# A change to a kernel

A Trainium2 kernel in raw Bass. Each change is traced through the code before it is run; then its result is given, and at the end why.

## The kernel

This version passes the check below. Parts that the changes do not touch are left out, as marked.

~~~python
from contextlib import ExitStack
import concourse.bass as bass
from concourse import mybir
F32 = mybir.dt.float32
U32 = mybir.dt.uint32
BF16 = mybir.dt.bfloat16
ALU = mybir.AluOpType
ACT = mybir.ActivationFunctionType
AX = mybir.AxisListType
B = 64
NP = 6
IMG = 36
TXT = 128
N = IMG + TXT
H = 128
HALF = N // 2
NH = 8
HD = H // NH
# ... lines 19 to 24 left out
SCALE = HD ** -0.5
# ... lines 26 to 33 left out
BLOCKS_MAX = (E + (CHOICES - 1) // 128 + 3) // 4 * 4
RING = 4
# ... lines 36 to 39 left out
def program(nc, x, txt, w_tok, b_tok, ln_g, ln_b, moves, ident_d, tri, rope, w_qk0, b_qk0, w_v0, b_v0,
            w_o0, w_qk1, one_row, w_v1, w_o1, g1, be1, g2, be2, w_r, w1, b1, w2, b2, out):
    with ExitStack() as ctx:
        def sb(name, shape, dt=F32):
            return ctx.enter_context(nc.sbuf_tensor(name, shape, dt))
        def sem(name):
            return ctx.enter_context(nc.semaphore(name))
# ... lines 47 to 49 left out
        choice_y = nc.dram_tensor("choice_y", [CHOICES, H], F32).ap()
        ps = ctx.enter_context(nc.psum_tensor("ps", [128, 8, 512], F32))
        ident = sb("ident", [128, 128])
        trif = sb("trif", [HALF, HALF])
        trib = sb("trib", [HALF, HALF], BF16)
        allb = sb("allb", [HALF, HALF], BF16)
        movem = sb("movem", [128, 4, 128])
        wtok = sb("wtok", [128, 6, 128])
        btok = sb("btok", [128, 1])
# ... lines 59 to 69 stand in the diff
        wv1 = sb("wv1", [128, 128])
        wo1 = sb("wo1", [128, 2, H])
        g1c = sb("g1c", [128, 1])
        be1c = sb("be1c", [128, 1])
        g2r = sb("g2r", [HALF, H])
        be2r = sb("be2r", [HALF, H])
        wr = sb("wr", [128, E])
        iota = sb("iota", [HALF, E])
        zeros = sb("zeros", [128, 2 * ROW])
        mhalf = sb("mhalf", [128, 8])
        b1c = sb("b1c", [128, E, FC])
        def two(name, shape, dt=F32):
            return [sb(f"{name}{p}", shape, dt) for p in range(2)]
        hin = two("hin", [HALF, 2, H])
        h1 = two("h1", [HALF, 2, H])
        xin = two("xin", [HALF, 2, H])
        xm = two("xm", [HALF, 2, H])
        xh = two("xh", [HALF, 2, H])
        xh2 = two("xh2", [HALF, 2, H])
        x2 = two("x2", [HALF, 2, 2, ROW])
        ln = range(3)
        stat = [two(f"stat{l}", [HALF, 2, 6]) for l in ln]
# ... lines 92 to 97 stand in the diff
        qk = two("qk", [128, 4, N])
        qkb = two("qkb", [128, 4, N], BF16)
        keys = two("keys", [128, 4, 2, N])
        qm = two("qm", [128, 2, N])
        mx = two("mx", [HALF, 2, NH * 32])
        va = two("va", [HALF, 2, NH, 32])
        big = two("big", [128, FC * CAP])
        pT = [b[0:HALF, :].rearrange("p (s h n) -> p s h n", s=2, h=NH) for b in big]
        cut = lambda b, o, n: big[b][:, o:o + n]
        ex = [cut(0, i * ROW, ROW) for i in range(RING)]
        eT = [cut(0, 516 + i * 128, 128) for i in range(2)]
        hT = [cut(0, 772 + i * F, F).rearrange("p (f c) -> p f c", f=FC) for i in range(2)]
        w1c = [k[:, :, :, :].rearrange("p j g n -> p (j g n)")[:, 0:F] for k in keys]
        count64 = cut(0, 1796, BLOCKS_MAX)
        ended = cut(0, 1796 + BLOCKS_MAX, BLOCKS_MAX)
        chunk = cut(0, 1796 + 2 * BLOCKS_MAX, BLOCKS_MAX)[0:1, :]
        ey = [cut(1, i * H, H) for i in range(RING)]
# ... lines 115 to 120 stand in the diff
        oT = two("oT", [128, 2, N])
        lg = two("lg", [HALF, 2, E])
        v8 = two("v8", [HALF, 2, 8])
        i8 = two("i8", [HALF, 2, 8], U32)
        dif = two("dif", [HALF, 2])
        e2 = two("e2", [HALF, 2])
        ix = two("ix", [HALF, 2, 2])
        oh = two("oh", [HALF, 2, 2, E], BF16)
        ohs = two("ohs", [HALF, 2, E], BF16)
        before = two("before", [HALF, 2, E])
# ... lines 131 to 139 left out
        store = sb("store", [128, 2 * B * H])
        resid = store[0:HALF, :].rearrange("p (t c) -> p t c", c=H)
        gate = sb("gate", [HALF, 2 * B * 2])
        with ExitStack() as early:
            def sa(name, shape):
                return early.enter_context(nc.sbuf_tensor(name, shape, F32))
# ... lines 146 to 156 left out
        spare = sb("spare", [128, 32 * H])
        wring = spare[:, :].rearrange("p (b w) -> p b w", b=RING)
        eu = [sb(f"eu{p}", [128, 1], U32) for p in range(RING)]
        number = [sb(f"number{p}", [128, 1]) for p in range(RING)]
        own = sb("own", [E, 2 * E])
        nblk = sb("nblk", [E, 4])
        ringw = sb("ringw", [E, 2])
        end_u = sb("end_u", [1, E], U32)
# ... lines 165 to 173 left out
        tables_step = sem("tables_step")
# ... lines 175 to 200 left out
        xT_ready = sems("xT_ready")
        qkv_ps = sems("qkv_ps")
        rope_step = sems("rope_step")
# ... lines 204 to 207 left out
        v_ready0 = sems("v_ready0")
        v_ready1 = sems("v_ready1")
# ... lines 210 to 249 left out
        ey_ready = sem("ey_ready")
        ey_out = [sem(f"ey_out{p}") for p in range(RING)]
        yl_in = [sem(f"yl_in{p}") for p in range(BUFS)]
        fin_step = sem("fin_step")
        fin_ready = sem("fin_ready")
        fin_out = [sem(f"fin_out{p}") for p in range(BUFS)]
        patch_consts = [
            (ident[:, :], ident_d), (movem[:, :, :], moves.rearrange("s p n -> p s n")),
            (wtok[:, :, :], w_tok.rearrange("(k p) n -> p k n", p=128)), (btok[:, :], b_tok),
# ... lines 259 to 266 stand in the diff
        ]
        def c1(n):
            return n + 1
        def c2(n, a):
            return n * 2 + (a + 1)
        def c4(n, a, s):
            return n * 4 + (2 * a + s + 1)
        def c8(n, a, s, half):
            return n * 8 + (4 * a + 2 * s + half + 1)
# ... lines 276 to 279 left out
        R = [ps[:, 4 * p:4 * p + 4, :] for p in range(2)]
        def bank(p, b, rows, c0, c1):
            return ps[0:rows, 4 * p + b, c0:c1]
        def schedule(eng, half, tail):
            last = B // 2 - 1
            def pair(n, more=True):
# ... lines 286 to 288 left out
                half((0, 0, n + 1), (1, 1, n), more)
# ... lines 290 to 334 left out
        def _(sp):
# ... lines 336 to 368 left out
            def load_weights(m, b):
                e = bass.ds(m * RING + b, 1)
                done = weights_in[b % 2]
                sp.dma_start(wring[:, b, 0:F], w1[e, :, :].rearrange("o h f -> (o h) f")).then_inc(done, 16)
                sp.dma_start(wring[:, b, F:2 * F].rearrange("p (f h) -> p f h", h=H),
                             w2[e, :, :].rearrange("o (q c) h -> (o q) c h", c=FC)).then_inc(done, 16)
                sp.dma_start(b2r[:, b, :], b2[e, :].broadcast_to([128, H])).then_inc(done, 16)
# ... lines 376 to 383 left out
            with sp.Fori(0, E // RING - 1) as m:
                for b in range(RING):
                    done = sp.value_load(end_u[0:1, bass.ds(m * RING + b, 1)], min_val=3, max_val=BLOCKS_MAX + 2)
                    sp.wait_ge(ey_ready, done)
# ... lines 388 to 403 left out
        def _(pe):
# ... lines 405 to 407 left out
            def patches(m, i):
                def turn_chunk(k):
# ... lines 410 to 414 left out
                    for j in range(NP):
                        ins = pe.transpose(ps[:, 6 * (k % 2) + j // 3, (j % 3) * ROWS:(j % 3 + 1) * ROWS],
# ... lines 417 to 420 left out
                for k in range(6):
# ... lines 422 to 426 left out
                    for g in range(2):
                        ins = pe.matmul(ps[:, 2 + g, 0:288], wtok[:, k, :], xT[k % 2][:, g, :],
                                        start=(k == 0), stop=(k == 5))
                ins.then_inc(emb_ps, 1)
            def tokens_of(m, i, more=True):
                pe.wait_ge(emb_sb, m * 2 + (i + 1) + 1)
                pe.wait_ge(tokT_sb, m * 2 + i + 1)
                for g in range(2):
                    for s, (di, dj) in enumerate([(0, 0), (0, 1), (0, -1), (1, 0), (-1, 0)]):
                        ins = pe.matmul(ps[:, 4 + g, 0:288], ident[:, :] if s == 0 else movem[:, s - 1, :],
                                        gpad[:, 8 * g:8 * g + 8, 1 + di:7 + di, 1 + dj:7 + dj],
                                        start=(s == 0), stop=(s == 4))
                ins.then_inc(tokT_ps, 1)
                pe.wait_ge(tokT_sb, m * 2 + (i + 1) + 1)
                pe.wait_ge(tok_sb, m * 2 + i + 1)
                for q in range(GRP // 2):
                    ins = pe.transpose(ps[0:2 * IMG, 6 + q // 4, (q % 4) * 128:(q % 4 + 1) * 128],
                                       tokT[:, q // 4, (q % 4) * 72:(q % 4 + 1) * 72], ident[:, :])
# ... lines 445 to 451 stand in the diff
                for t in range(2):
                    ins = pe.transpose(bank(p, b, 128, HALF * t, HALF * (t + 1)), src[:, t], ident[0:HALF, 0:HALF])
                ins.then_inc(done, 1)
            def scores(p, a, n, s, half):
                if s == 0:
                    pe.wait_ge(keys_ready[p], c2(n, a))
                    pe.wait_ge(qm_ready[p], c2(n, a))
                else:
                    pe.wait_ge(exp_done[p], c8(n, a, 0, half))
                for g in range(2):
                    for j in (2 * half, 2 * half + 1):
                        ins = pe.matmul(bank(p, j, HALF, g * N, (g + 1) * N), keys[p][:, j, g, s * HALF:(s + 1) * HALF],
                                        qm[p][:, g, :], start=True, stop=True)
                ins.then_inc(st_ps[p], 1)
            def project(p, a, n):
                pe.wait_ge(xT_ready[p], c2(n, a))
                if not first(n) and a == 1:
# ... lines 469 to 477 stand in the diff
                if not first(n):
# ... lines 479 to 485 stand in the diff
                    pe.wait_ge(max_done[p], c8(n, a, 0, i))
                elif i == 0:
                    pe.wait_ge(qkb_ready[p], c2(n, a))
                else:
                    pe.wait_ge((v_ready0, v_ready1)[a][p], c1(n))
                    if a == 1:
                        pe.wait_ge(qk_copied[p], n * 2 + 2)
                for g in range(2):
                    for j in (2 - 2 * i, 3 - 2 * i):
                        r = 32 * j
                        ins = pe.matmul(bank(p, j, HALF, g * N, (g + 1) * N),
                                        qkb[p][r:r + HD, g, s * HALF:(s + 1) * HALF],
                                        qkb[p][r:r + HD, 2 + g, :], start=True, stop=True)
                ins.then_inc(sm_ps[p], 1)
            def max_turn(p, a, n):
                pe.wait_ge(max_done[p], c8(n, a, 1, 1))
                for g in range(2):
                    for s in range(2):
                        ins = pe.transpose(bank(p, 0, 128, g * N + s * HALF, g * N + (s + 1) * HALF),
                                           mx[p][:, s, g * 128:(g + 1) * 128], ident[0:HALF, 0:HALF])
                ins.then_inc(mT_ps[p], 1)
            def weighted(p, a, n):
                pe.wait_ge(exp_done[p], c8(n, a, 1, 1))
                for g in range(2):
                    for s in range(2):
                        for j in range(4):
                            ins = pe.matmul(ps[32 * j:32 * j + 32, 4 * p, g * N:(g + 1) * N], va[p][:, s, 4 * g + j, :],
                                            pT[p][:, s, 2 * j + g, :], start=(s == 0), stop=(s == 1))
                ins.then_inc(o_ps[p], 1)
            def idle_products(p, count):
                for _ in range(count):
                    pe.matmul(bank(p, 3, 128, 0, 512), ident[:, :].bitcast(BF16)[:, 0:128],
                              zeros[:, :].bitcast(BF16)[:, 0:512], start=True, stop=True)
            def out_project(p, a, n):
                pe.wait_ge(oT_ready[p], c2(n, a))
                for t in range(2):
                    for g in range(2):
                        ins = pe.matmul(bank(p, 2, HALF, t * H, (t + 1) * H), oT[p][:, g, t * HALF:(t + 1) * HALF],
                                        (wo0 if a == 0 else wo1)[:, g, :], start=(g == 0), stop=(g == 1))
# ... lines 525 to 528 left out
            def logits(p, n):
                pe.wait_ge(x2T_ready[p], c1(n))
                for t in range(2):
                    ins = pe.matmul(bank(p, 1, HALF, t * E, (t + 1) * E), x2T[p][:, t * HALF:(t + 1) * HALF],
                                    wr[:, :], start=True, stop=True)
                ins.then_inc(lg_ps[p], 1)
            def counts(p, n):
                pe.wait_ge(ohs_ready[p], c1(n))
                o0, o1 = ohs[p][:, 0, :], ohs[p][:, 1, :]
                pe.matmul(bank(p, 1, HALF, 0, E), trib[:, :], o0, start=True, stop=True)
                pe.matmul(bank(p, 1, HALF, E, 2 * E), allb[:, :], o0, start=True, stop=False)
                pe.matmul(bank(p, 1, HALF, E, 2 * E), trib[:, :], o1, start=False, stop=True)
                pe.matmul(bank(p, 1, HALF, 2 * E, 3 * E), allb[:, :], o0, start=True, stop=False)
                pe.matmul(bank(p, 1, HALF, 2 * E, 3 * E), allb[:, :], o1, start=False, stop=True).then_inc(cnt_ps[p], 1)
            def half(light, heavy, more=True):
                lp, la, lnum = light
                if heavy:
                    hp, ha, hn = heavy
                    scores(hp, ha, hn, 0, 0)
                if la == 1:
                    out_project(lp, 0, lnum)
                    if heavy:
# ... lines 551 to 554 left out
                    if heavy:
# ... lines 556 to 560 left out
                    for s in range(2):
                        for i in range(2):
                            max_scores(lp, 1, lnum, s, i)
                            if heavy and s == 1:
                                idle_products(hp, 1 + 1 * i)
                        if heavy and s == 0:
                            weighted(hp, ha, hn)
                            idle_products(hp, 2)
                        if heavy and ha == 0 and not first(hn) and s == 0:
                            turn_rows(hp, hn - 1)
                else:
                    if more:
# ... lines 573 to 578 left out
                    if more:
                        project(lp, 0, lnum)
                        project_partners(lp, lnum)
                    if heavy:
                        scores(hp, ha, hn, 0, 1)
                        scores(hp, ha, hn, 1, 0)
                    if more:
                        for i in range(2):
                            max_scores(lp, 0, lnum, 0, i)
                    if heavy:
                        scores(hp, ha, hn, 1, 1)
                    if more:
                        for i in range(2):
                            max_scores(lp, 0, lnum, 1, i)
                    if heavy:
# ... lines 594 to 597 left out
                if heavy and ha == 0 and not first(hn) and la == 1:
                    logits(hp, hn - 1)
                if more:
                    max_turn(lp, la, lnum)
                    if heavy:
                        idle_products(hp, 2 if la == 1 else 1)
                if heavy and ha == 0 and not first(hn) and la == 0:
# ... lines 605 to 615 left out
            def block_tables():
                pe.wait_ge(table_step, 6)
                pe.matmul(ps[0:E, 6, 0:1], own[:, E:2 * E], nblk[:, 2:3], start=True, stop=True)
                pe.matmul(ps[0:1, 6, E:2 * E], nblk[:, 2:3], own[:, E:2 * E], start=True, stop=True).then_inc(table_ps, 1)
                pe.wait_ge(table_step, 8)
                pe.matmul(ps[0:1, 6, 0:BLOCKS_MAX], ringw[:, 0:1], ended[0:E, :], start=True, stop=True)
                pe.matmul(ps[0:1, 6, BLOCKS_MAX:2 * BLOCKS_MAX], ringw[:, 1:2], ended[0:E, :], start=True, stop=True)
                pe.matmul(ps[0:1, 7, 0:BLOCKS_MAX], nblk[:, 2:3], ended[0:E, :], start=True, stop=True).then_inc(table_ps, 1)
                pe.wait_ge(table_step, 13)
            block_tables()
            def turn_slots(m, p, look):
                pe.wait_ge(rows_in[p], m * 16 + 16)
                pe.wait_ge(eT_ready, m * 4 + p + 1)
                pe.transpose(ps[:, p % 2, 0:128], ex[p][:, 0:H], ident[:, :]).then_inc(eT_ps, 1)
            def first_product(m, p, look):
                pe.wait_ge(eT_ready, m * 4 + p + 3)
                for f in range(FC):
                    if not (first(m) and p == 0):
                        pe.wait_ge(gelu_done, m * 16 + (4 * p + f - 3) + 1)
                    pe.matmul(ps[:, 2 + f, 0:128], w1c[p % 2][:, f * 128:(f + 1) * 128], eT[p % 2][:, :], start=True, stop=True).then_inc(h_ps, 1)
            def second_product(m, p, b):
                pe.wait_ge(ey_ready, m * 4 + p + 1)
                for f in range(FC):
                    if f == 0:
                        pe.wait_ge(gelu_done, m * 16 + (4 * p + 4) + 1)
                    ins = pe.matmul(ps[:, 6 + p % 2, 0:128], hT[p % 2][:, f, :],
# ... lines 642 to 646 left out
        def _(act):
# ... lines 648 to 651 left out
            with act.Fori(0, 2) as it:
                for i in range(2):
                    act.wait_ge(emb_ps, it * 2 + (i + 1) + 1)
                    act.wait_ge(tokT_ps, it * 2 + i + 1)
                    for j in range(NP):
                        ins = act.activation(gpad[:, :, 1:7, 1 + j],
                                             ps[:, 2 + j // 3, (j % 3) * ROWS:(j % 3 + 1) * ROWS].rearrange("p (b i) -> p b i", i=NP),
                                             ACT.Identity)
                    ins.then_inc(emb_sb, 1)
                    part = CAP // (B // GRP)
                    act.dma_start(slots_x[0:SLOTS, :].rearrange("(e s) h -> e s h", e=E)[
                        :, bass.ds((it * 2 + i) * part, part), :].rearrange("e (s w) h -> e s (w h)", w=2),
                        zeros[0:E, None, :].broadcast_to([E, part // 2, 2 * ROW])).then_inc(slots_zeroed, 16)
                    act.wait_ge(tokT_ps, it * 2 + (i + 1) + 1)
                    act.wait_ge(tok_ps, it * 2 + i + 1)
                    act.activation(tokT[:, :, :], ps[:, 4:6, 0:288], ACT.Identity, bias=btok[:, 0:1]).then_inc(tokT_sb, 1)
            act.dma_start(slots_x[SLOTS:SLOTS + 128, :], zeros[:, 0:ROW]).then_inc(slots_zeroed, 16)
            act.dma_start(slots_x[0:SLOTS, :].rearrange("(e s) h -> e s h", e=E)[:, CAP:STRIDE, :].rearrange(
                "e (s w) h -> e s (w h)", w=2), zeros[0:E, None, :].broadcast_to([E, (STRIDE - CAP) // 2, 2 * ROW])
                ).then_inc(slots_zeroed, 16)
            act.wait_ge(consts_in, 16 * len(consts))
            def exponentials(p, a, n, s, half):
                act.wait_ge(st_ps[p], c8(n, a, s, half))
                act.activation(pT[p][:, s, 4 * half:4 * half + 4, :].rearrange("p (b g) n -> p b (g n)", b=2),
                               R[p][0:HALF, 2 * half:2 * half + 2, 0:2 * N], ACT.Exp, scale=SCALE).then_inc(exp_done[p], 1)
# ... lines 677 to 683 stand in the diff
            def copy_rows(p, n):
                act.wait_ge(x2T_ps[p], c1(n))
                act.activation(x2T[p][:, :], bank(p, 1, 128, 0, N), ACT.Identity).then_inc(x2T_ready[p], 1)
            def copy_logits(p, n):
# ... lines 688 to 693 stand in the diff
                ins.then_inc(keys_ready[p], 1)
            def half(light, heavy, more=True):
                lp, la, lnum = light
                if heavy:
                    hp, ha, hn = heavy
                    exponentials(hp, ha, hn, 0, 0)
                if la == 0 and more:
# ... lines 701 to 706 stand in the diff
                if heavy and la == 1:
                    exponentials(hp, ha, hn, 1, 1)
                if la == 1:
                    act.wait_ge(qkv_ps[lp], lnum * 3 + 3)
                    act.activation(qkb[lp][:, :, :].rearrange("p (b g) n -> p b (g n)", b=2), R[lp][:, 0:2, 0:2 * N],
                                   ACT.Identity).then_inc(qkb_ready[lp], 1)
# ... lines 713 to 721 stand in the diff
                    copy_rows(hp, hn - 1)
                if la == 1:
                    act.wait_ge(qk_copied[lp], lnum * 2 + 2)
                    spread_keys(lp, 1, lnum)
                    if lp == 1:
                        act.dma_start(choice_y.rearrange("(n q r) c -> n q r c", q=HALF, r=8)[bass.ds(lnum, 1)].rearrange(
                            "o q r c -> (o q) r c"), zeros[0:HALF, None, 0:H].broadcast_to([HALF, 8, H])
                        ).then_inc(choices_zeroed, 16)
                elif more:
                    act.wait_ge(qk_roped[lp], c1(lnum))
                    spread_keys(lp, 0, lnum)
                if heavy and ha == 0 and not first(hn) and la == 0:
                    copy_rows(hp, hn - 1)
                if heavy and ha == 0 and not first(hn):
# ... lines 736 to 755 left out
            def hidden(m, p, look):
                for f in range(FC):
# ... lines 758 to 760 left out
                    act.activation(hT[p % 2][:, f, :], ps[:, 2 + f, 0:128], ACT.Gelu_apprx_tanh,
# ... lines 762 to 777 left out
        def _(pool):
# ... lines 779 to 785 left out
            with pool.Fori(0, 4) as it:
                pool.wait_ge(tok_norm, it * 2 + 1)
                settled(pool)
                pool.tensor_scalar(tve[:, :], tmv[:, :, 1], EPS, None, ALU.add).then_inc(tok_step, 1)
# ... lines 790 to 793 left out
                g = lng[:, None, :].broadcast_to([2 * IMG, 8, H])
                b = lnb[:, None, :].broadcast_to([2 * IMG, 8, H])
                pool.tensor_tensor(tok2[:, :, :], tok[:, :, :], g, ALU.mult).then_inc(tok_step, 1)
                pool.wait_ge(tok_step, it * 4 + 3)
                pool.tensor_tensor(tok[:, :, :], tok2[:, :, :], b, ALU.add).then_inc(tok_step, 1)
# ... lines 799 to 804 left out
            def deviations(l, p, n):
                pool.wait_ge(stat_step[l][p], n * 2 + 2)
                settled(pool)
                pool.tensor_scalar(ve[l][p][:, :, 0], mv[l][p][:, :, 1], EPS, None, ALU.add).then_inc(ve_ready[l][p], 1)
# ... lines 809 to 812 left out
            def deviations_twice(p, n):
                pool.wait_ge(stat_step[1][p], n * 2 + 2)
                settled(pool)
                pool.tensor_scalar(ve[1][p][:, :, 1], mv[1][p][:, :, 1], 1.0 + EPS, EPS * EPS, ALU.mult, ALU.add
# ... lines 817 to 820 left out
            def normalize(l, p, n, src, out, done):
                pool.wait_ge(rs_ready[l][p], n * 2 + 2 if l == 1 else c1(n))
                settled(pool)
                for t in range(2):
                    ins = pool.tensor_scalar(out[p][:, t, :], src[p][:, t, :], mv[l][p][:, t, 0:1], rs[l][p][:, t, 0:1],
                                             ALU.subtract, ALU.mult)
                ins.then_inc(done[p], 1)
            def expert_rows(p, n):
                pool.wait_ge(h_ready[p], c2(n, 1))
                pool.tensor_tensor(resid[:, bass.ds(n * 4 + 2 * p, 2), :], h1[p][:, :, :], xm[p][:, :, :], ALU.add
# ... lines 831 to 834 left out
                pool.tensor_tensor(xh2[p][:, :, :], xh2[p][:, :, :], g2r[:, None, :].broadcast_to([HALF, 2, H]),
                                   ALU.mult).then_inc(xh2_step[p], 1)
# ... lines 837 to 839 left out
                pool.tensor_scalar(x2[p][:, :, :, H], x2[p][:, :, :, H], float(4 * N), None, ALU.add)
                pool.wait_ge(xh2_step[p], n * 2 + 2)
                pool.tensor_tensor(x2[p][:, :, :, 0:H], xh2[p][:, :, None, :].broadcast_to([HALF, 2, 2, H]),
                                   be2r[:, None, None, :].broadcast_to([HALF, 2, 2, H]), ALU.add).then_inc(x2_ready[p], 1)
# ... lines 844 to 852 left out
            def half(light, heavy, more=True):
                lp, la, lnum = light
                next_image = heavy and heavy[1] == 1 and not (isinstance(heavy[2], int) and heavy[2] == B // 2 - 1)
                if la == 1:
                    deviations_twice(lp, lnum)
                if next_image:
                    deviations(0, heavy[0], heavy[2] + 1)
                if la == 1:
                    deviations(1, lp, lnum)
                    normalize(1, lp, lnum, h1, xin, xin_ready)
                    if not first(lnum):
# ... lines 864 to 870 stand in the diff
                        expert_rows(lp, lnum - 1)
            def tail(n):
                expert_rows(1, n)
                pool.iota(count64[0:E, :], [[1, BLOCKS_MAX]], base=0, channel_multiplier=0,
                          allow_small_or_imprecise_dtypes=True).then_inc(iota_done, 1)
                for p in range(2):
                    scatter(p, n)
            for p in range(2):
                pool.iota(x2[p][:, :, :, H], [[2 * HALF, 2], [1, 2]], base=2 * N * p - 4 * N - int(BIG), channel_multiplier=2,
# ... lines 880 to 886 left out
            def write_rows(m, p):
# ... lines 888 to 890 left out
                pool.tensor_scalar(eu[p][:, :], number[p][:, :], BIG, None, ALU.add).then_inc(number_used, 1)
# ... lines 892 to 901 left out
        @block.vector
        def _(dve):
            for s in (patch_sb, tok_sb, patch_rows):
                dve.sem_inc(s, 1)
            for s in (eT_ready, ey_ready):
                dve.sem_inc(s, 2)
            dve.sem_inc(fin_ready, BUFS)
            dve.memset(zeros[:, :], 0.0)
            dve.memset(gpad[:, :, :, :], 0.0)
# ... lines 911 to 916 stand in the diff
                dve.memset(va[p][:, :, :, HD:32], 1.0)
            dve.memset(dif[0][:, :], 0.0).then_inc(memset_done, 1)
            def gather_patches(m, i):
                dve.wait_ge(xs_in[i], m * (16 * GRP) + 16 * GRP)
                dve.wait_ge(patch_ps, m * 12 + 6 * i + 1)
                for j in range(NP):
                    ins = dve.tensor_copy(xr[:, j, :].rearrange("p (c w) -> p c w", w=16),
                                          xs[i][:, :, :, 16 * j:16 * j + 16].rearrange("p c y w -> p (c y) w"))
                ins.then_inc(patch_rows, 1)
            def patches(m, i):
                for k in range(6):
# ... lines 928 to 931 left out
                    dve.tensor_copy(xT[k % 2][:, :, :], ps[:, b:b + 2, 0:288]).then_inc(patch_sb, 1)
            def tokens_of(m, i, more=True):
                dve.wait_ge(tok_ps, m * 2 + (i + 1) + 1)
                dve.wait_ge(tok_out, m * 32 + (16 * i + 16))
                dve.tensor_copy(tok[:, :, :].rearrange("p (g q) c -> p g (q c)", g=2), ps[0:2 * IMG, 6:8, :]
# ... lines 937 to 946 left out
                if more:
                    gather_patches(m + 1, i)
                dve.wait_ge(tok_step, m * 8 + (4 * i + 2))
                for q in range(8):
                    ins = dve.tensor_scalar(tok[:, q, :], tok[:, q, :], tmv[:, q, 0:1], trs[:, q:q + 1],
                                            ALU.subtract, ALU.mult)
                ins.then_inc(tok_norm, 1)
            gather_patches(0, 0)
            def first_patches(m, i):
                patches(m, i)
                if first(m) and i == 0:
                    gather_patches(0, 1)
# ... lines 959 to 970 stand in the diff
                    ins = dve.bn_stats(stat[l][p][:, t, :], src[p][:, t, :])
                ins.then_inc(stat_step[l][p], 1)
                dve.wait_ge(stat_step[l][p], n * 2 + 1)
                settled(dve)
                for t in range(2):
                    ins = dve.bn_aggr(mv[l][p][:, t, :], stat[l][p][:, t, :])
                ins.then_inc(stat_step[l][p], 1)
            def normalize(l, p, n, src, c, out, done):
                dve.wait_ge(rs_ready[l][p], n * 2 + 1 if l == 1 else c1(n))
                for t in range(2):
                    ins = dve.tensor_scalar(out[p][:, t, :], src[p][:, t, :], mv[l][p][:, t, 0:1], rs[l][p][:, t, c:c + 1],
                                            ALU.subtract, ALU.mult)
                ins.then_inc(done[p], 1)
            def add_residual(p, a, n):
# ... lines 985 to 990 left out
                dve.tensor_tensor((h1 if a == 0 else xm)[p][:, :, :],
                                  bank(p, 2, HALF, 0, 2 * H).rearrange("p (t c) -> p t c", t=2),
                                  (hin if a == 0 else xin)[p][:, :, :], ALU.add).then_inc(h_ready[p], 1)
                dve.wait_ge(h_ready[p], c2(n, a))
            def maxima(p, a, n, s, i):
                dve.wait_ge(sm_ps[p], c8(n, a, s, i))
                b = 2 - 2 * i
                dve.tensor_reduce(mx[p][:, s, :].rearrange("p (g j r) -> p j g r", g=2, j=4)[:, b:b + 2, :, HD],
                                  R[p][0:HALF, b:b + 2, 0:2 * N].rearrange("p b (g n) -> p b g n", g=2),
                                  AX.X, ALU.max, negate=True).then_inc(max_done[p], 1)
            def top_two(p, n):
# ... lines 1002 to 1010 left out
                dve.tensor_tensor(dif[p][:, :], v8[p][:, :, 1], v8[p][:, :, 0], ALU.subtract).then_inc(idx_ready[p], 1)
# ... lines 1012 to 1014 left out
                dve.tensor_tensor(oh[p][:, :, :, :].rearrange("p t k e -> p (t k) e"),
                                  iota[:, None, :].broadcast_to([HALF, 4, E]),
                                  ix[p][:, :, :].rearrange("p t k -> p (t k)")[:, :, None].broadcast_to([HALF, 4, E]),
                                  ALU.is_equal).then_inc(top_step[p], 1)
                dve.wait_ge(top_step[p], n * 3 + 3)
                dve.tensor_tensor(ohs[p][:, :, :], oh[p][:, :, 0, :], oh[p][:, :, 1, :], ALU.add).then_inc(ohs_ready[p], 1)
            def read_counts(p, n):
                dve.wait_ge(cnt_ps[p], c1(n))
                dve.wait_ge(taken_ready, n * 2 + (p + 1))
                dve.tensor_tensor(before[p][:, :, :], bank(p, 1, HALF, 0, 2 * E).rearrange("p (t e) -> p t e", t=2),
                                  taken[p][:, None, :].broadcast_to([HALF, 2, E]), ALU.add)
                dve.tensor_tensor(taken[1 - p][:, :], bank(p, 1, HALF, 2 * E, 3 * E), taken[p][:, :], ALU.add
# ... lines 1027 to 1029 left out
            def find_slots(p, n):
                dve.tensor_tensor(sel[p][:, :, :, :], before[p][:, :, None, :].broadcast_to([HALF, 2, 2, E]),
                                  oh[p][:, :, :, :], ALU.mult).then_inc(slot_step[p], 1)
                dve.wait_ge(slot_step[p], n * 7 + 1)
                dve.tensor_reduce(pos[p][:, :, :], sel[p][:, :, :, :], AX.X, ALU.add).then_inc(slot_step[p], 1)
# ... lines 1035 to 1038 left out
                dve.scalar_tensor_tensor(slf[p][:, :, :], ix[p][:, :, :], float(STRIDE), mnp[p][:, :, :], ALU.mult, ALU.add)
                dve.tensor_scalar(off[p][:, :, :], keep[p][:, :, :], -BIG, BIG, ALU.mult, ALU.add).then_inc(slot_step[p], 1)
# ... lines 1041 to 1043 left out
                dve.tensor_tensor(scu[p][:, :, :], slf[p][:, :, :], off[p][:, :, :], ALU.add).then_inc(scu_ready[p], 1)
                dve.wait_ge(e2_ready[p], c1(n))
                dve.tensor_scalar(gt[p][:, :, 1], e2[p][:, :], 1.0, None, ALU.add).then_inc(slot_step[p], 1)
# ... lines 1047 to 1049 left out
                dve.tensor_tensor(gt[p][:, :, 1], gt[p][:, :, 0], e2[p][:, :], ALU.mult).then_inc(slot_step[p], 1)
                dve.wait_ge(slot_step[p], n * 7 + 7)
                dve.tensor_tensor(gate[:, bass.ds(n * 8 + 4 * p, 4)], gt[p][:, :, :].rearrange("p t k -> p (t k)"),
                                  keep[p][:, :, :].rearrange("p t k -> p (t k)"), ALU.mult).then_inc(gate_done[p], 1)
            def denominators(p, a, n):
                dve.wait_ge(o_ps[p], c2(n, a))
                dve.transpose(sums[p][:, :, :].rearrange("p b c -> p (b c)"), bank(p, 0, 128, 0, 32 * BLOCKS)
                              ).then_inc(den_step[p], 1)
            def reciprocals(p, a, n):
                dve.wait_ge(den_step[p], n * 6 + (3 * a + 1))
                dve.reciprocal(inv[p][:, :], sums[p][:, :, HD]).then_inc(den_step[p], 1)
                dve.wait_ge(den_step[p], n * 6 + (3 * a + 2))
                dve.transpose(rc[p][:, :], inv[p][:, :, None].broadcast_to([128, BLOCKS, 32])).then_inc(den_step[p], 1)
            def look_at_image(p, n):
                dve.wait_ge(hin_in[p], n * 48 + 48)
                statistics(0, p, n, hin)
            def normalize_image(p, n):
                normalize(0, p, n, hin, 0, xh, xh_ready)
            def rotate(p, n):
                for m in range(2):
                    dve.wait_ge(qkv_ps[p], n * 3 + (m + 1))
                    dve.tensor_tensor(rt[p][:, 4 * m:4 * m + 4, :].rearrange("p (b g) n -> p b (g n)", b=2),
# ... lines 1072 to 1086 stand in the diff
                                  ALU.mult).then_inc(oT_ready[p], 1)
            def half(light, heavy, more=True):
                lp, la, lnum = light
                next_image = heavy and heavy[1] == 1 and not (isinstance(heavy[2], int) and heavy[2] == B // 2 - 1)
                if la == 1:
                    add_residual(lp, 0, lnum)
                    statistics(1, lp, lnum, h1)
                    normalize(1, lp, lnum, h1, 1, xh, xh_ready)
                    if not first(lnum):
                        read_counts(lp, lnum - 1)
                    if next_image:
                        look_at_image(heavy[0], heavy[2] + 1)
                    if not first(lnum):
                        find_slots(lp, lnum - 1)
                    if next_image:
                        normalize_image(heavy[0], heavy[2] + 1)
                else:
                    if next_image:
                        look_at_image(heavy[0], heavy[2] + 1)
                        normalize_image(heavy[0], heavy[2] + 1)
# ... lines 1107 to 1109 left out
                    if more:
                        rotate(lp, lnum)
                if more:
                    for s in range(2):
                        for i in range(2):
                            maxima(lp, la, lnum, s, i)
                if heavy:
                    denominators(*heavy)
                if more:
                    dve.wait_ge(mT_ps[lp], c2(lnum, la))
                    if la == 0:
                        dve.wait_ge(qk_roped[lp], c1(lnum))
                    dve.tensor_tensor(qm[lp][:, :, :], qk[lp][:, 0:2, :],
                                      bank(lp, 0, 128, 0, 2 * N).rearrange("p (g n) -> p g n", g=2), ALU.add
                                      ).then_inc(qm_ready[lp], 1)
                if heavy:
                    reciprocals(*heavy)
                    weighted_means(*heavy)
                if heavy and heavy[1] == 0 and not first(heavy[2]):
                    top_two(heavy[0], heavy[2] - 1)
# ... lines 1130 to 1143 left out
            def block_tables():
                dve.tensor_tensor(own[:, 0:E], taken[0][0:E, :], ident[0:E, 0:E], ALU.mult)
                dve.tensor_tensor(own[:, E:2 * E], trif[0:E, 0:E], ident[0:E, 0:E], ALU.add)
# ... lines 1147 to 1149 left out
                dve.tensor_reduce(nblk[:, 3:4], ident[0:E, RING - 1:E:RING], AX.X, ALU.add).then_inc(table_step, 1)
                dve.wait_ge(table_step, 1)
                dve.tensor_scalar(ringw[:, 1:2], nblk[:, 3:4], -float(RING), 1.0, ALU.mult, ALU.add)
                dve.tensor_reduce(nblk[:, 0:1], own[:, 0:E], AX.X, ALU.add).then_inc(table_step, 1)
                dve.wait_ge(table_step, 2)
                dve.tensor_scalar(nblk[:, 1:2], nblk[:, 0:1], 1.0 / 128, None, ALU.mult).then_inc(table_step, 1)
# ... lines 1156 to 1159 left out
                dve.tensor_reduce(nblk[:, 3:4], own[:, 0:STEPS - 1], AX.X, ALU.add).then_inc(table_step, 1)
                dve.wait_ge(table_step, 5)
                dve.tensor_scalar(nblk[:, 2:3], nblk[:, 3:4], 1.0, None, ALU.add).then_inc(table_step, 1)
                dve.wait_ge(table_ps, 1)
                dve.tensor_copy(nblk[:, 3:4], ps[0:E, 6, 0:1]).then_inc(table_step, 1)
                dve.tensor_scalar(end_u[:, :], ps[0:1, 6, E:2 * E], 2.0, None, ALU.add)
# ... lines 1166 to 1169 left out
                past, turn_of, begun = ps[0:1, 6, 0:BLOCKS_MAX], ps[0:1, 6, BLOCKS_MAX:2 * BLOCKS_MAX], ps[0:1, 7, 0:BLOCKS_MAX]
                at = lambda table, o: table[:, o:o + BLOCKS_MAX]
                dve.tensor_tensor(chunk, count64[0:1, :], begun, ALU.subtract).then_inc(table_step, 1)
                dve.tensor_scalar(at(expert_u, 3), past, float(E - 1), None, ALU.min)
                dve.tensor_scalar(at(wait_u, 2), past, 1.0, float(E), ALU.add, ALU.min)
# ... lines 1175 to 1177 left out
                dve.tensor_scalar(chunk, chunk, 128.0, float(LASTROW), ALU.mult, ALU.min).then_inc(table_step, 1)
                dve.wait_ge(table_step, 11)
                dve.scalar_tensor_tensor(chunk, past, float(STRIDE), chunk, ALU.mult, ALU.add).then_inc(table_step, 1)
# ... lines 1181 to 1183 left out
            def copy_slots(m, p, look):
# ... lines 1185 to 1190 left out
                dve.tensor_copy(eT[p % 2][:, :], ps[:, p % 2, 0:128]).then_inc(eT_ready, 1)
                dve.wait_ge(number_used, m * RING + (p + 1))
                dve.tensor_copy(number[p][:, :], ex[p][:, H:ROW]).then_inc(number_done, 1)
            def results(m, p, look):
                dve.wait_ge(ey_out[p], m * 16 + 16)
                dve.wait_ge(ey_ps, m * 4 + p + 2)
                dve.tensor_tensor(ey[p][:, :], ps[:, 6 + p % 2, 0:128],
                                  b2r[:, bass.ds(look[1], 1), :].rearrange("p o h -> p (o h)"), ALU.add).then_inc(ey_ready, 1)
# ... lines 1199 to 1206 left out
            with dve.Fori(0, B // 8) as it:
                for p in range(BUFS):
                    dve.wait_ge(yl_in[p], it * 32 + 32)
                    dve.wait_ge(fin_out[p], it * 32 + 32)
                    for t in range(4):
                        ins = dve.scalar_tensor_tensor(tmpd[p][:, t, :], yl[p][:, t, 0, :],
                                                       gate[:, bass.ds(it * 32 + (8 * p + 2 * t), 1)],
                                                       resid[:, bass.ds(it * 16 + (4 * p + t), 1), :].rearrange("p o c -> p (o c)"),
                                                       ALU.mult, ALU.add)
                    ins.then_inc(fin_step, 1)
                    dve.wait_ge(fin_step, it * BUFS + (p + 1))
                    for t in range(4):
                        ins = dve.scalar_tensor_tensor(fin[p][:, t, :], yl[p][:, t, 1, :],
                                                       gate[:, bass.ds(it * 32 + (8 * p + 2 * t + 1), 1)], tmpd[p][:, t, :],
                                                       ALU.mult, ALU.add)
                    ins.then_inc(fin_ready, 1)
def host_layout(i):
    import numpy as np
    f = {k: np.asarray(v) for k, v in i.items()}
    a = {"x": f["x"], "txt": f["txt"]}
    w = np.zeros((3, 16, 16, H), np.float32)
# ... lines 1228 to 1235 left out
    a["b_tok"] = np.concatenate([f["L0_tok_b_main"], f["L0_tok_b_sx"], f["L0_tok_b_sx"], f["L0_tok_b_sy"],
                                 f["L0_tok_b_sy"]])[:, None]
    a["ln_g"], a["ln_b"] = f["L0_tok_ln_g"][None], f["L0_tok_ln_b"][None]
    moves = np.zeros((4, H, H), np.float32)
# ... lines 1240 to 1242 left out
    a["moves"] = moves
    a["ident_d"] = np.eye(128, dtype=np.float32)
    before = np.triu(np.ones((HALF, HALF), np.float32), 1)
    a["tri"] = before
    freqs = np.float32(1.0) / np.float32(10000.0) ** (np.arange(0, HD, 2, dtype=np.float32) / np.float32(HD))
    ang = np.outer(np.arange(N, dtype=np.float32), freqs).astype(np.float32)
    cos, sin = np.cos(ang).T, np.sin(ang).T
    rope = np.zeros((128, 8, N), np.float32)
# ... lines 1251 to 1256 stand in the diff
        wt = wt.reshape(wt.shape[0], NH, HD)
        if other:
            wt = wt.reshape(-1, NH, HD // 2, 2)[..., ::-1].reshape(-1, NH, HD)
        o = np.zeros((wt.shape[0], NH, 32), np.float32)
        o[:, :, :HD] = wt
        return o.reshape(-1, 2, 128)
# ... lines 1263 to 1269 stand in the diff
    a["w_o0"] = heads_in(f["L0_attn_Wproj"].T)
    a["w_o0"][HD, 0] = f["L0_attn_bproj"]
    a["w_qk1"] = np.concatenate([heads(f["L0_ffn_wq"]), heads(f["L0_ffn_wk"])], 1)
    one = np.zeros((128, 1), np.float32)
    one[HD::32] = 1
    a["one_row"] = one
    a["w_v1"], a["w_o1"] = f["L0_ffn_wv"], heads_in(f["L0_ffn_wo"])
    a["g1"], a["be1"] = f["L0_ffn_ln1_g"][:, None], f["L0_ffn_ln1_b"][:, None]
# ... lines 1278 to 1280 left out
    return {k: np.ascontiguousarray(v) for k, v in a.items()}
_ORDER = ["x", "txt", "w_tok", "b_tok", "ln_g", "ln_b", "moves", "ident_d", "tri", "rope", "w_qk0", "b_qk0",
          "w_v0", "b_v0", "w_o0", "w_qk1", "one_row", "w_v1", "w_o1", "g1", "be1", "g2", "be2", "w_r", "w1", "b1",
# ... lines 1284 to 1296 left out
~~~

## The check

Each version is built for the chip and then run in the instruction-level simulator with its race detector on. The run must end, and the outputs must be finite and agree with the reference within bounds. A version can fail by a data race, a semaphore race, a deadlock, NaN or inf, wrong values, a read of memory that it has not written, or a refusal by the build. The simulator fills memory that was never written with NaN and refuses most reads of bytes that still belong to an earlier tile.

## Change 1, to the kernel above

~~~diff
--- before.py
+++ after.py
@@ -59,11 +59,8 @@
         lng = sb("lng", [2 * IMG, H])
         lnb = sb("lnb", [2 * IMG, H])
         ropet = sb("ropet", [128, 8, N])
-        bqk0 = sb("bqk0", [128, 8])
-        ropeb = sb("ropeb", [128, 4, N])
         wqk0 = sb("wqk0", [128, 8, 128])
         wv0 = sb("wv0", [128, 128])
-        bv0 = sb("bv0", [HALF, H])
         wo0 = sb("wo0", [128, 2, H])
         wqk1 = sb("wqk1", [128, 4, 128])
         onerow = sb("onerow", [128, 1])
@@ -92,6 +89,7 @@
         mv = [two(f"mv{l}", [HALF, 2, 2]) for l in ln]
         ve = [two(f"ve{l}", [HALF, 2, 2]) for l in ln]
         rs = [two(f"rs{l}", [HALF, 2, 2]) for l in ln]
+        imT = two("imT", [128, N])
         xhT = two("xhT", [128, N])
         x2T = two("x2T", [128, N])
         rt = two("rt", [128, 8, N])
@@ -115,6 +113,8 @@
         b2r = cut(1, RING * H, RING * H).rearrange("p (b h) -> p b h", h=H)
         tab = cut(1, 2 * RING * H, 5 * (BLOCKS_MAX + RING)).rearrange("p (t n) -> p t n", t=5)
         row_u, now_u, soon_u, expert_u, wait_u = (tab[0:1, t, :].bitcast(U32) for t in range(5))
+        lastqk = cut(0, 0, 8 * H)[0:H - 1, :].rearrange("p (g c) -> p g c", g=8)
+        lastv = cut(0, 8 * H, H)[0:H - 1, :]
         sums = two("sums", [128, BLOCKS, 32])
         inv = two("inv", [128, BLOCKS])
         rc = two("rc", [128, 32 * BLOCKS])
@@ -259,8 +259,10 @@
             (lng[:, :], ln_g.broadcast_to([2 * IMG, H])), (lnb[:, :], ln_b.broadcast_to([2 * IMG, H])),
         ]
         consts = [
-            (trif[:, :], tri), (ropet[:, :, :], rope), (bqk0[:, :], b_qk0),
-            (wqk0[:, :, :], w_qk0), (wv0[:, :], w_v0), (bv0[:, :], b_v0.broadcast_to([HALF, H])), (wo0[:, :, :], w_o0),
+            (trif[:, :], tri), (ropet[:, :, :], rope),
+            (wqk0[0:H - 1, :, :], w_qk0[0:H - 1]), (wqk0[H - 1:H, :, :], b_qk0),
+            (lastqk, w_qk0[H - 1:H].broadcast_to([H - 1, 8, H])), (wv0[0:H - 1, :], w_v0[0:H - 1]),
+            (wv0[H - 1:H, :], b_v0), (lastv, w_v0[H - 1:H].broadcast_to([H - 1, H])), (wo0[:, :, :], w_o0),
             (wqk1[:, :, :], w_qk1), (onerow[:, :], one_row), (wv1[:, :], w_v1),
             (wo1[:, :, :], w_o1), (g1c[:, :], g1), (be1c[:, :], be1), (g2r[:, :], g2.broadcast_to([HALF, H])),
             (be2r[:, :], be2.broadcast_to([HALF, H])), (wr[:, :], w_r), (b1c[:, :, :], b1),
@@ -445,7 +447,7 @@
                 ins.then_inc(tok_ps, 1)
             patch_order(pe, patches, tokens_of)
             pe.wait_ge(memset_done, 1)
-            pe.wait_ge(tables_step, 6)
+            pe.wait_ge(tables_step, 2)
             pe.wait_ge(consts_in, 16 * len(consts))
             pe.wait_ge(tok_sb, 4 + 1)
             def turn(p, b, src, done):
@@ -469,9 +471,9 @@
                     pe.wait_ge(cnt_read[p], c1(n - 1))
                 for g in range(4):
                     pe.matmul(bank(p, g // 2, 128, (g % 2) * N, (g % 2 + 1) * N), (wqk0 if a == 0 else wqk1)[:, g, :],
-                              xhT[p][:, :], start=True, stop=True)
+                              (imT if a == 0 else xhT)[p][:, :], start=True, stop=True)
                 for t in range(2):
-                    ins = pe.matmul(bank(p, t, HALF, 2 * N, 2 * N + H), xhT[p][:, t * HALF:(t + 1) * HALF],
+                    ins = pe.matmul(bank(p, t, HALF, 2 * N, 2 * N + H), (imT if a == 0 else xhT)[p][:, t * HALF:(t + 1) * HALF],
                                     (wv0 if a == 0 else wv1)[:, :], start=True, stop=True)
                 ins.then_inc(qkv_ps[p], 1)
             def project_partners(p, n):
@@ -479,7 +481,7 @@
                     pe.wait_ge(h_ready[p], c2(n - 1, 1))
                 for g in range(4, 8):
                     ins = pe.matmul(bank(p, g // 2, 128, (g % 2) * N, (g % 2 + 1) * N), wqk0[:, g, :],
-                                    xhT[p][:, :], start=True, stop=True)
+                                    imT[p][:, :], start=True, stop=True)
                 ins.then_inc(qkv_ps[p], 1)
             def max_scores(p, a, n, s, i):
                 if s == 1:
@@ -677,7 +679,7 @@
             def copy_turned(p, a, n):
                 act.wait_ge(xT_ps[p], c2(n, a))
                 if a == 0:
-                    act.activation(xhT[p][:, :], bank(p, 0, 128, 0, N), ACT.Identity).then_inc(xT_ready[p], 1)
+                    act.activation(imT[p][0:H - 1, :], bank(p, 0, H - 1, 0, N), ACT.Identity).then_inc(xT_ready[p], 1)
                 else:
                     act.activation(xhT[p][:, :], bank(p, 0, 128, 0, N), ACT.Identity, bias=be1c[:, 0:1],
                                    scale=g1c[:, 0:1]).then_inc(xT_ready[p], 1)
@@ -688,6 +690,10 @@
                 act.wait_ge(lg_ps[p], c1(n))
                 act.activation(lg[p][:, :, :], bank(p, 1, HALF, 0, 2 * E).rearrange("p (t e) -> p t e", t=2),
                                ACT.Identity).then_inc(lg_ready[p], 1)
+            def copy_values(p, done):
+                act.activation(va[p][:, :, :, 0:HD],
+                               ps[0:HALF, 4 * p:4 * p + 2, 2 * N:2 * N + H].rearrange("p t (h d) -> p t h d", d=HD),
+                               ACT.Identity).then_inc(done[p], 1)
             def spread_keys(p, a, n):
                 for j in range(4):
                     ins = act.activation(keys[p][32 * j:32 * j + 32, j, :, :], qk[p][32 * j:32 * j + 32, 2:4, :], ACT.Identity)
@@ -701,6 +707,10 @@
                     copy_turned(lp, 0, lnum)
                 if heavy:
                     exponentials(hp, ha, hn, 0, 1)
+                if la == 0 and more:
+                    act.wait_ge(rope_step[lp], lnum * 2 + 1)
+                    copy_values(lp, v_ready0)
+                if heavy:
                     exponentials(hp, ha, hn, 1, 0)
                 if la == 1:
                     copy_turned(lp, 1, lnum)
@@ -713,9 +723,7 @@
                     act.activation(qk[lp][:, 0:2, :], bank(lp, 0, 128, 0, 2 * N), ACT.Identity).then_inc(qk_copied[lp], 1)
                     act.activation(qk[lp][:, 2:4, :], bank(lp, 1, 128, 0, 2 * N), ACT.Identity, bias=onerow[:, 0:1]
                                    ).then_inc(qk_copied[lp], 1)
-                    act.activation(va[lp][:, :, :, 0:HD],
-                                   ps[0:HALF, 4 * lp:4 * lp + 2, 2 * N:2 * N + H].rearrange("p t (h d) -> p t h d", d=HD),
-                                   ACT.Identity).then_inc(v_ready1[lp], 1)
+                    copy_values(lp, v_ready1)
                 if heavy and la == 0:
                     exponentials(hp, ha, hn, 1, 1)
                 if heavy and ha == 0 and not first(hn) and la == 1:
@@ -864,7 +872,7 @@
                         scatter(lp, lnum - 1)
                 else:
                     if more:
-                        pool.wait_ge(rope_step[lp], lnum * 3 + 3)
+                        pool.wait_ge(rope_step[lp], lnum * 2 + 2)
                         pool.tensor_tensor(qk[lp][:, :, :], rt[lp][:, 0:4, :], rt[lp][:, 4:8, :], ALU.add
                                            ).then_inc(qk_roped[lp], 1)
                     if not first(lnum):
@@ -911,6 +919,7 @@
             dve.memset(allb[:, :], 1.0)
             dve.memset(taken[0][:, :], 0.0).then_inc(taken_ready, 1)
             for p in range(2):
+                dve.memset(imT[p][:, :], 1.0)
                 dve.memset(bank(p, 0, 128, 2 * N, 32 * BLOCKS), 1.0)
                 dve.memset(keys[p][:, :, :, :], 0.0)
                 dve.memset(mx[p][:, :, :], 0.0)
@@ -959,12 +968,8 @@
             patch_order(dve, first_patches, tokens_of)
             dve.wait_ge(consts_in, 16 * len(consts))
             dve.tensor_copy(trib[:, :], trif[:, :]).then_inc(tables_step, 1)
-            for g in range(4):
-                dve.tensor_scalar(ropeb[:, g, :], ropet[:, g, :], bqk0[:, g:g + 1], None, ALU.mult)
-                dve.tensor_scalar(rt[0][:, g, :], ropet[:, 4 + g, :], bqk0[:, 4 + g:5 + g], onerow[:, 0:1] if g >= 2 else 0.0,
-                                  ALU.mult, ALU.add).then_inc(tables_step, 1)
-            dve.wait_ge(tables_step, 5)
-            dve.tensor_tensor(ropeb[:, :, :], ropeb[:, :, :], rt[0][:, 0:4, :], ALU.add).then_inc(tables_step, 1)
+            dve.tensor_tensor(wqk0[0:H - 1, :, :], wqk0[0:H - 1, :, :], lastqk, ALU.subtract)
+            dve.tensor_tensor(wv0[0:H - 1, :], wv0[0:H - 1, :], lastv, ALU.subtract).then_inc(tables_step, 1)
             dve.wait_ge(iota_done, 1)
             def statistics(l, p, n, src):
                 for t in range(2):
@@ -1072,15 +1077,8 @@
                                       R[p][:, 2 * m:2 * m + 2, 0:2 * N],
                                       ropet[:, 4 * m:4 * m + 4, :].rearrange("p (b g) n -> p b (g n)", b=2), ALU.mult
                                       ).then_inc(rope_step[p], 1)
-                    if m == 0:
-                        dve.wait_ge(rope_step[p], n * 3 + 1)
-                        dve.tensor_tensor(rt[p][:, 0:4, :], rt[p][:, 0:4, :], ropeb[:, :, :], ALU.add).then_inc(rope_step[p], 1)
-                dve.wait_ge(rope_step[p], n * 3 + 3)
+                dve.wait_ge(rope_step[p], n * 2 + 2)
                 dve.tensor_tensor(qkb[p][:, :, :], rt[p][:, 0:4, :], rt[p][:, 4:8, :], ALU.add).then_inc(qkb_ready[p], 1)
-                dve.tensor_tensor(va[p][:, :, :, 0:HD],
-                                  ps[0:HALF, 4 * p:4 * p + 2, 2 * N:2 * N + H].rearrange("p t (h d) -> p t h d", d=HD),
-                                  bv0[:, :].rearrange("p (h d) -> p h d", d=HD)[:, None, :, :].broadcast_to([HALF, 2, NH, HD]),
-                                  ALU.add).then_inc(v_ready0[p], 1)
             def weighted_means(p, a, n):
                 dve.wait_ge(den_step[p], n * 6 + (3 * a + 3))
                 dve.tensor_tensor(oT[p][:, :, :].rearrange("p g n -> p (g n)"), bank(p, 0, 128, 0, 2 * N), rc[p][:, 0:2 * N],
@@ -1251,6 +1249,7 @@
     for j in range(4):
         for d in range(HD):
             rope[32 * j + d, 0:4] = cos[d // 2]
+            rope[32 * j + HD, 0:4] = 1
             rope[32 * j + d, 4:8] = sin[d // 2] if d % 2 else -sin[d // 2]
     a["rope"] = rope
     def heads(wt, other=False):
@@ -1263,7 +1262,8 @@
     wq, wk, wv = (f["L0_attn_Wqkv"][n * H:(n + 1) * H].T for n in range(3))
     bq, bk, bv = (f["L0_attn_bqkv"][n * H:(n + 1) * H] for n in range(3))
     a["w_qk0"] = np.concatenate([heads(wq), heads(wk), heads(wq, True), heads(wk, True)], 1)
-    a["b_qk0"] = np.concatenate([heads(bq[None]), heads(bk[None]), heads(bq[None], True), heads(bk[None], True)], 1)[0].T
+    a["b_qk0"] = np.concatenate([heads(bq[None]), heads(bk[None]), heads(bq[None], True), heads(bk[None], True)], 1)
+    a["b_qk0"][0, 2:4, HD::32] = 1
     a["w_v0"], a["b_v0"] = wv, bv[None]
     def heads_in(wt):
         return heads(wt.T).transpose(2, 1, 0)
~~~

### Trace

1. Hunks in order.
- `bqk0`, `ropeb`, `bv0` leave SBUF.
- `imT` = two [128, 164] F32 tiles.
- `lastqk`, `lastv` are views of `big[0]`, columns 0..1023 and 1024..1151, partitions 0..126.
- `consts`: `wqk0`/`wv0` rows 0..126 from the weights, row 127 from the biases, plus two broadcast loads of the last weight row.
- PE waits `tables_step` 2 instead of 6.
- `project` with a = 0 and `project_partners` read `imT`.
- ACT `copy_turned` with a = 0 writes `imT[p][0:H - 1, :]`.
- New ACT `copy_values`; in `half` with la = 0 it follows a wait on `rope_step`, and the la = 1 copy uses it too.
- Pool waits `rope_step` at `lnum * 2 + 2`.
- DVE memsets `imT` to 1.
- DVE startup: two subtracts replace the rope bias table.
- `rotate` loses the bias add and the value copy.
- Host: rope row 32j+HD set to 1, `b_qk0` kept as [1, 8, 128] with ones in groups 2:4.

2. Arithmetic. Is dropping feature 127 valid? With a = 0 the rows are `xh`, written by `normalize_image` as (x - mean) * rs, with no gain in the copy. The 128 features of a token therefore sum to zero, so x127 = -(x0 + ... + x126). The sum over k of W[k] x[k] becomes the sum over k < 127 of (W[k] - W[127]) x[k]. The subtracts make exactly those rows, and row 127, holding the bias, meets the constant 1. Rounding is fp32 size. The source of the a = 0 transpose is in a left-out line; `xh` with `xh_ready` is the only printed candidate.

3. The ones column. The old table added 1 at key rows through `onerow` for g >= 2. Now `a["b_qk0"][0, 2:4, HD::32] = 1` sets columns 16, 48, 80, 112 of both key groups, and `rope[32 * j + HD, 0:4] = 1` lets them through. Query columns there have zero weight and zero bias, so 1 * 0 = 0. Rope 4:8 at that row stays 0. The result is 1 for keys and 0 for queries, as before. Swapped groups get swapped biases through `heads(..., True)`, so rotation acts on q + b, which equals the old `ropeb` sum.

4. Shapes. `heads(bq[None])` gives [1, 2, 128]; four joined on axis 1 give [1, 8, 128], which fits `wqk0[H - 1:H, :, :]`. `lastqk` is [127, 8, 128] against `broadcast_to([H - 1, 8, H])`. `lastv` is [127, 128]. Partition 127 alone is a DMA destination, not an engine start. The Trainium skill has a 127-partition DMA land on one engine; its few hundred descriptors are far below 65,535. A repeated source is allowed. How the DRAM inputs get their shapes is left out.

5. Does `big[0]` hold something else at that time? Printed users are `pT[0]` (exponentials), `ex`, `eT`, `hT` and the tables, all later. `exponentials` waits `st_ps`, which needs PE past `tables_step` 2, which comes after the second subtract. The first subtract precedes it in DVE's strict FIFO. Thus the scratch is read before it is overwritten. The loads themselves are covered by `dve.wait_ge(consts_in, 16 * len(consts))`, whose count grows with the list.

6. `tables_step`: trib copy 1, `wv0` subtract 2. PE waits 2, and reads `wqk0`, `wv0`, `trib` only later. The removed wait at 5 guarded `ropeb` and `rt[0]`, both gone. The subtracts take inputs starting at partition 0 and have identical input and output patterns, so quadrants agree and in-place use is element on element. Nothing reads their results on DVE.

7. `imT`, first writer. The memset covers all 128 partitions before `memset_done`; PE waits that before any turn; ACT writes rows 0..126 after `xT_ps`. Row 127 is never written again, so PE reads 1. For the next image, ACT's overwrite follows `xT_ps`, whose transpose stands after both `imT` products on PE; matmuls complete in order, per the Trainium skill's TensorE page. The write is ordered after the old reads.

8. `rope_step` count. Per image: m = 0 gives 2n+1, m = 1 gives 2n+2. Image 0: 1, 2; image 1: 3, 4; image 31: 63, 64. Waits: ACT 2n+1, DVE and Pool 2n+2. All increments come from DVE in order, so no wait can be met by another one. Pool's sum reads both halves of `rt` after 2n+2. Could a left-out line still use the factor 3? None is printed.

9. PSUM conflict between ACT and DVE. `copy_values` reads banks 4p, 4p+1, columns 328..455. `rotate` m = 0 reads the same banks, columns 0..327. The Trainium skill makes any two engines on one bank and quadrant a collision even for reads. ACT waits `lnum * 2 + 1`, raised by the m = 0 multiply on completion, so they are apart. The m = 1 multiply, running beside ACT, reads R[p][:, 2:4], banks 2 and 3. That wait also implies `qkv_ps` 3n+1, so the value products have landed.

10. PE next. `max_scores` s = 0, i = 0 writes banks 2, 3 after `qkb_ready`, which follows m = 1. With i = 1 it writes banks 0, 1 after `v_ready0` c1(n), now raised by ACT's read of them. DVE `maxima` i = 0 reads banks 2, 3. No overlap remains.

11. `va`. Its old reader is `weighted(p, 1, n-1)`, in an earlier half on PE; `project(p, 0, n)` comes after it, and `rope_step` follows its `qkv_ps`. The new reader, `weighted(p, 0, n)`, is behind `max_scores`' wait for `v_ready0`. Columns HD:32 stay 1 from the memset. Both hold.

12. Deadlock, middle trip, light (0,0,n+1), heavy (1,1,n). ACT: exp(0,0), copy_turned, exp(0,1), wait rope, copy, exp(1,0). PE: scores(0,0), project (needs copy_turned), partners, scores(0,1), scores(1,0) (needs exp(0,0)), max_scores i = 0 (needs DVE), i = 1 (needs the copy), scores(1,1) (needs exp(0,1)). ACT's exp(0,1) needs only scores(0,1), issued before any wait on ACT's copy. DVE reaches m = 0 after the image statistics, whose `rs_ready` depends on Pool `deviations`; the ACT half up to the copy is printed in full and has no part in it. Pool calls `deviations` before its `rope_step` wait. No cycle is visible; DVE lines 1107 to 1109 are left out.

13. Ends. First trip, no heavy: copy_turned, wait rope 1, copy; PE project feeds DVE. With `more` false, ACT skips the copy exactly where DVE skips `rotate` and PE skips `project`. Counts stay matched.

14. Operands and space. ACT's 127-partition read from PSUM and write to SBUF start at 0. The value copy has the same form as the old la = 1 copy. Removed bytes per partition: 32 + 2624 + 512; added: 1312. Space shrinks.

15. Weighing. No printed line yields a fault. The riskiest new access is ACT's read of the value columns beside DVE's rope multiply, closed by `act.wait_ge(rope_step[lp], lnum * 2 + 1)`; the reuse of `big[0]` is closed by `pe.wait_ge(tables_step, 2)`. Remaining doubt lies in left-out lines. The forecast is a pass.

Verdict before the run: it passes the check (chance of passing: 88 in 100).

### Result

The version passed the check.

## Why change 1 passed

A near version failed with a data race:

~~~text
PsumBankConflict: PSUM bank conflict (core 0): Activation READ(ps) and the earlier DVE READ(ps) both use PSUM bank 0, partitions 0-31, and nothing orders them: the earlier instruction is DVE instruction #179 and engine Activation is only synchronized with DVE instructions through #176.
Prior Instruction I-4122 : DVE TensorTensor wait:S[qkv_ps0]>=1 out=[dt.float32@rt0_set:[[1312, 128], [1, 656]]] in=[dt.float32@ps_set:[[4096, 128], [512, 2], [1, 328]], dt.float32@ropet_set:[[1312, 128], [1, 656]]] op=AluOpType.mult  update:S[rope_step0]++1
[cut]
~~~

From that version to this one:

~~~diff
--- before.py
+++ after.py
@@ -709,5 +709,5 @@
                     exponentials(hp, ha, hn, 0, 1)
                 if la == 0 and more:
-                    act.wait_ge(qkv_ps[lp], lnum * 3 + 1)
+                    act.wait_ge(rope_step[lp], lnum * 2 + 1)
                     copy_values(lp, v_ready0)
                 if heavy:
~~~

The change moves the value copy for a = 0 from DVE to ACT. `copy_values` reads `ps[0:HALF, 4 * p:4 * p + 2, 2 * N:2 * N + H]`, columns 328 to 455 of banks 4p and 4p+1. DVE's first multiply in `rotate` reads columns 0 to 327 of the same banks. Disjoint columns do not help: the Trainium skill's PSUM page has two engines collide on one bank and quadrant, ScalarE and VectorE reads included.

`act.wait_ge(rope_step[lp], lnum * 2 + 1)` keeps them apart. DVE raises `rope_step` twice per image, and 2n+1 arrives when the multiply of banks 4p and 4p+1 completes. The second multiply reads the other two banks.

The near version waited on `qkv_ps[lp], lnum * 3 + 1` there. That is the very count which releases DVE's multiply, so it does not order ACT behind that multiply. The message shows this: I-4122 is the DVE multiply with `wait:S[qkv_ps0]>=1` and `update:S[rope_step0]++1`, and ACT was synchronized with DVE only through #176, while the multiply is #179. The second instruction is cut; `copy_values` is the likely one.

In the kernel before the change DVE made both reads, so no second engine was there.

The trace in hindsight. The forecast was right. Step 9 decided it: it named the shared banks, the rule that reads collide too, and the wait that parts ACT from the first multiply. No step that the forecast rests on is found false; step 6 is loose in calling `rt[0]` gone, since only its startup use went and `rotate` still writes the tile. The recount agrees: `rope_step` reaches 63 and 64 at image 31, and 3168 bytes leave against 1312 added.

Steps 2, 8 and 12 left something to unprinted lines: the source of the a = 0 transpose, a stray factor 3, and DVE's lines before `rotate`. The pass settles these for the simulator; a chip was not run.

To carry over. When a PSUM read moves to another engine, check that its wait orders it behind the engine still reading that bank, even at other columns; a wait on the matmul that filled the bank does not order it behind a read that waits for that same matmul.
